# A change to a kernel

A Trainium2 kernel in raw Bass. Each change is traced through the code before it is run; then its result is given, and at the end why.

## The inputs

From the reference program:

~~~python
kernel_name = 'mk_adaln_d1_jaxref_r8_52db2d'
~~~

The reference program's inputs, by name, type and shape:

~~~text
L0_attn_x: float32 [8, 1024, 128]
L0_attn_Wq: float32 [128, 128]
L0_attn_Wk: float32 [128, 128]
L0_attn_Wv: float32 [128, 128]
L0_attn_Wbeta: float32 [128, 16]
L0_attn_b_beta: float32 [16]
L0_attn_Wo: float32 [128, 128]
L0_attn_b_o: float32 [128]
L0_attn_ln_g: float32 [128]
L0_attn_ln_b: float32 [128]
L0_ffn_ln_gamma: float32 [128]
L0_ffn_ln_beta: float32 [128]
L0_ffn_gate_w: float32 [8, 128]
L0_ffn_w1: float32 [8, 256, 128]
L0_ffn_w2: float32 [8, 128, 256]
L0_c: float32 [8, 128]
L0_wmod: float32 [128, 768]
~~~

## The kernel

This version passes the check below. Parts that the changes do not touch are left out, as marked.

~~~python
from contextlib import ExitStack
import concourse.bass as bass
from concourse import mybir
F32 = mybir.dt.float32
F32R = mybir.dt.float32r
U32 = mybir.dt.uint32
ALU = mybir.AluOpType
ACT = mybir.ActivationFunctionType
AX_X = mybir.AxisListType.X
P = 128
TILES = 4
TOK = TILES * P
EPS = 1e-5
GATE_FLOOR = 0.25
EXP_SQUARINGS = 2
SPLIT = (0, 1, 3, 4)
class Group:
    def __init__(self, b, k):
        self.b, self.k = b, k
    def __add__(self, n):
        return Group(self.b, self.k + n)
    def __sub__(self, n):
        return Group(self.b, self.k - n)
    @property
    def slot(self):
        return self.k % 2
    @property
    def number(self):
        return 2 * self.b + self.k
    @property
    def batch(self):
        return self.b + self.k // 2
def exists(group):
    return not isinstance(group.b, int) or group.number >= 0
def nth(group, per, n):
    return (2 * per) * group.b + (per * group.k + n)
def turn(group, by=16):
    return by * group.b + by * (group.k // 2 + 1)
def adaln_moe_kernel(nc, x, cT, wmod, wq, wk, wv, wbeta, b_beta, wo, vectors, gateT,
                     w1T, w2T, out):
    GROUPS = x.shape[0]
    BATCHES = cT.shape[1]
    HEADS = wbeta.shape[1]
    D = P // HEADS
    E = gateT.shape[1]
    assert GROUPS == 2 * BATCHES and E == 8
    with ExitStack() as ctx:
        def sb(name, shape, dt=F32):
            return ctx.enter_context(nc.sbuf_tensor(name, shape, dt))
        def psum(name, shape):
            return ctx.enter_context(nc.psum_tensor(name, shape, F32))
        def sem(name):
            return ctx.enter_context(nc.semaphore(name))
        up_ps = psum("up_ps", [P, 3, TOK])
        down_ps = psum("down_ps", [P, 2, TOK])
        ps0 = psum("ps0", [P, TOK])
        ps1 = psum("ps1", [P, TOK])
        ps2 = psum("ps2", [P, TOK])
        W2_SPLIT = max(SPLIT) + 1
        ident = sb("ident", [P, P])
        minus_half = sb("minus_half", [P, TILES])
# ... lines 62 to 73 left out
        Q, K, V, BETA, OUT = range(5)
# ... lines 75 to 95 left out
        row_cols = sb("row_cols", [P, BATCHES, 4])
        scale_h = sb("scale_h", [P, BATCHES])
        rows = sb("rows", [P, BATCHES, 4, P])
        SCALE_A, SHIFT_A, SCALE_B, SHIFT_B = range(4)
# ... lines 100 to 105 left out
        ln1_nmr = sb("ln1_nmr", [P, TILES])
        n1_tm = sb("n1_tm", [P, TOK])
        h_cm = sb("h_cm", [P, TOK])
        h_hi = sb("h_hi", [P, TOK], F32R)
        h_lo = sb("h_lo", [P, TOK], F32R)
        beta_tanh = sb("beta_tanh", [P, TOK])
        beta_cm = sb("beta_cm", [P, TOK])
        vsum_cm = sb("vsum_cm", [P, TOK])
        kv_cm = sb("kv_cm", [P, TOK])
        state_cm = sb("state_cm", [P, 2, TOK])
        o_cm = sb("o_cm", [P, TOK])
        o_hi = sb("o_hi", [P, TOK], F32R)
        o_lo = sb("o_lo", [P, TOK], F32R)
        z_cm = sb("z_cm", [P, TOK])
        xb_tm = sb("xb_tm", [P, 2, TOK])
        lnz_bn = sb("lnz_bn", [P, TILES, 6])
        lnz_mv = sb("lnz_mv", [P, TILES, 2])
        lnz_ve = sb("lnz_ve", [P, TILES])
        lnz_r = sb("lnz_r", [P, TILES])
        lnz_neg = sb("lnz_neg", [P, TILES])
        lnz_nmr = sb("lnz_nmr", [P, TILES])
        nz_tm = sb("nz_tm", [P, TOK])
        nza_tm = sb("nza_tm", [P, TOK])
        x2_tm = sb("x2_tm", [P, 4 * TOK])
# ... lines 130 to 177 left out
        consts = sem("consts")
# ... lines 179 to 181 left out
        mods_ps_done = sem("mods_ps_done")
        mod_cols_done = sem("mod_cols_done")
        half_b_beta_done = sem("half_b_beta_done")
        attn_split = sem("attn_split")
# ... lines 186 to 202 left out
        n1_done = sem("n1_done")
        n1_turned = sem("n1_turned")
        h_done = sem("h_done")
        h_hi_done = sem("h_hi_done")
        h_lo_done = sem("h_lo_done")
        beta_ps_done = sem("beta_ps_done")
        v_ps_done = sem("v_ps_done")
        k_ps_done = sem("k_ps_done")
        q_ps_done = sem("q_ps_done")
        beta_tanh_done = sem("beta_tanh_done")
        vsum_done = sem("vsum_done")
        beta_done = sem("beta_done")
        kv_done = sem("kv_done")
        scan_done = sem("scan_done")
        o_done = sem("o_done")
# ... lines 218 to 221 left out
        xb_done = sem("xb_done")
        z_turned = sem("z_turned")
        lnz_bn_done = sem("lnz_bn_done")
        lnz_mv_done = sem("lnz_mv_done")
        lnz_ve_done = sem("lnz_ve_done")
        lnz_r_done = sem("lnz_r_done")
        lnz_neg_done = sem("lnz_neg_done")
        lnz_nmr_done = sem("lnz_nmr_done")
        nz_done = sem("nz_done")
        nza_done = sem("nza_done")
        x2_done = sem("x2_done")
# ... lines 233 to 277 left out
        gated_turned = sem("gated_turned")
        out_done = sem("out_done")
        block = ctx.enter_context(nc.Block())
        def run(engine, slot):
            def step(experts, late, early):
                for s in range(E):
                    slot(s, experts, late, early)
            step(None, None, Group(0, 0))
            step(None, Group(0, 0), Group(0, 1))
            for k in range(2):
                step(Group(0, k), Group(0, k + 1), Group(0, k + 2))
            with engine.Fori(1, BATCHES - 2) as b:
                for k in range(2):
                    step(Group(b, k), Group(b, k + 1), Group(b, k + 2))
            for k in range(2):
                step(Group(BATCHES - 2, k), Group(BATCHES - 2, k + 1), Group(BATCHES - 2, k + 2))
            last = BATCHES - 1
            step(Group(last, 0), Group(last, 1), None)
            step(Group(last, 1), None, None)
        def tile(t):
            return slice(t * P, (t + 1) * P)
        def tiles_of(rows):
            return lambda t: rows[:, tile(t)]
        CHUNKS = 2 * E
        UP_BANK = [0, 1, 2] * 5 + [1]
        def chunk_before(c):
            for back in range(1, CHUNKS):
                if UP_BANK[(c - back) % CHUNKS] == UP_BANK[c]:
                    return (c - back) % CHUNKS, int(c < back)
        split_before = [sum(e < n for e in SPLIT) for n in range(E + 1)]
        NS = len(SPLIT)
        def first_of_all(g):
            return isinstance(g.b, int) and g.number == 0
        def has_next(g):
            return not (isinstance(g.b, int) and g.number + 1 >= GROUPS)
        def row_of(which, g, tiles=None):
            batch = g.batch
            if tiles is None:
                start = batch * (4 * P) + which * P
                flat = rows[:].rearrange("p b w c -> p (b w c)")
                return flat[:, start:start + P] if isinstance(start, int) else flat[:, bass.ds(start, P)]
            at = slice(batch, batch + 1) if isinstance(batch, int) else bass.ds(batch, 1)
            return rows[:, at, which, :].broadcast_to([P, TILES, P])
        def batch_col(cols_of_batches, g):
            batch = g.batch
            return cols_of_batches[:, batch:batch + 1] if isinstance(batch, int) \
                else cols_of_batches[:, bass.ds(batch, 1)]
        def x2_of(g, first=0, width=TOK):
            start = (g.batch % 2) * (2 * TOK) + (g.slot * TOK + first)
            return x2_tm[:, start:start + width] if isinstance(start, int) else x2_tm[:, bass.ds(start, width)]
        def settle(engine):
            engine.nop(nofuse=True)
        def by_tile(rows):
            return rows.rearrange("p (t c) -> p t c", t=TILES)
        def row_bank(b):
            return down_ps[:, b % 2, :]
        def gb_of(g):
            return batch_col(gates[:, 1, :], g)
        @block.sync
        def _(sp):
            def load_x(g):
                if exists(g - 2):
                    sp.wait_ge(n1_done, nth(g - 2, 1, 1))
                    settle(sp)
                    sp.wait_ge(xb_done, nth(g - 2, 1, 1))
                settle(sp)
                sp.dma_start(x_tm[:, g.slot, :], x[g.number]).then_inc(x_loaded[g.slot], 16)
# ... lines 345 to 355 left out
            def slot(s, experts, late, early):
                if s == 1 and early and has_next(early) and not first_of_all(early):
                    load_x(early + 1)
                if s == 0 and experts:
                    sp.wait_ge(comb_em_done, nth(experts, 1, 1))
                    settle(sp)
                    if exists(experts - 1):
                        sp.wait_ge(comb_spread, nth(experts - 1, E, E))
                        settle(sp)
                    sp.dma_start(comb_row[0:1, :], comb_em[:]).then_inc(row_loaded, 16)
                if s == 7 and experts and exists(experts - 1):
                    store(experts - 1)
            def store(g):
                sp.wait_ge(out_done, nth(g, 1, 1))
                settle(sp)
                sp.dma_start(out[g.number], out_tm[:, g.slot, :]).then_inc(stored[g.slot], 16)
# ... lines 372 to 376 left out
        def _(pool):
# ... lines 378 to 387 left out
            def rstd(g, mv, mv_done, ve, ve_done, r, r_done, r_used):
                pool.wait_ge(mv_done, nth(g, 1, 1))
                settle(pool)
                nc.gpsimd.tensor_scalar(ve[:], mv[:, :, 1], 1.0, EPS, ALU.mult, ALU.add).then_inc(ve_done, 1)
                pool.wait_ge(ve_done, nth(g, 1, 1))
                if exists(g - 1):
                    pool.wait_ge(r_used, nth(g - 1, 1, 1))
                nc.gpsimd.tensor_tensor(r[:], ve[:], minus_half[:], ALU.pow).then_inc(r_done, 1)
            def shift(g, mv, neg, neg_done, r, r_done, nmr, nmr_done):
                nc.gpsimd.tensor_scalar(neg[:], mv[:, :, 0], -1.0, 0.0, ALU.mult, ALU.add).then_inc(neg_done, 1)
                pool.wait_ge(neg_done, nth(g, 1, 1))
                settle(pool)
                pool.wait_ge(r_done, nth(g, 1, 1))
                nc.gpsimd.tensor_tensor(nmr[:], neg[:], r[:], ALU.mult).then_inc(nmr_done, 1)
            def ln1_scales(g):
                rstd(g, ln1_mv, ln1_mv_done, ln1_ve, ln1_ve_done, ln1_r, ln1_r_done, n1_done)
                shift(g, ln1_mv, ln1_neg, ln1_neg_done, ln1_r, ln1_r_done, ln1_nmr, ln1_nmr_done)
            def spread(g, e):
                if e == 0:
                    pool.wait_ge(row_loaded, nth(g, 16, 16))
                if e >= 4:
                    pool.wait_ge(scaled_done, nth(g, E, e - 3))
                elif exists(g - 1):
                    pool.wait_ge(scaled_done, nth(g - 1, E, e + 5))
                settle(pool)
                nc.gpsimd.partition_broadcast(comb_cm[:, e % 4, :], comb_row[0:1, e * TOK:(e + 1) * TOK], P)\
                    .then_inc(comb_spread, 1)
            def add_expert(g, e):
                pool.wait_ge(scaled_done, nth(g, E, e + 1))
                if e >= 2:
                    pool.wait_ge(sum_done, nth(g, E - 1, e - 1))
                nc.gpsimd.tensor_tensor(sum_cm[:, g.slot, :], sum_cm[:, g.slot, :], scaled_cm[:, e % 2, :], ALU.add)\
                    .then_inc(sum_done, 1)
            def slot(s, experts, late, early):
                if experts and s == 0 and exists(experts - 1):
                    add_expert(experts - 1, E - 1)
                if late:
                    if s == 0:
                        rstd(late, lnz_mv, lnz_mv_done, lnz_ve, lnz_ve_done, lnz_r, lnz_r_done, nz_done)
                        shift(late, lnz_mv, lnz_neg, lnz_neg_done, lnz_r, lnz_r_done, lnz_nmr, lnz_nmr_done)
                    if s == 2:
                        rstd(late, ln2_mv, ln2_mv_done, ln2_ve, ln2_ve_done, ln2_r, ln2_r_done, n2_done)
                        shift(late, ln2_mv, ln2_neg, ln2_neg_done, ln2_r, ln2_r_done, ln2_nmr, ln2_nmr_done)
                if early and s == 1:
                    pool.wait_ge(h_hi_done, nth(early, 1, 1))
                    if exists(early - 1):
                        pool.wait_ge(q_ps_done, nth(early - 1, 1, 1))
                    nc.gpsimd.tensor_tensor(h_lo[:], h_cm[:], h_hi[:].bitcast(F32), ALU.subtract)\
                        .then_inc(h_lo_done, 1)
                if experts:
                    if s == 0:
                        spread(experts, 0)
                    elif s == 1:
                        spread(experts, 1)
                        spread(experts, 2)
                    elif s < 7:
                        spread(experts, s + 1)
                    if s >= 2:
                        add_expert(experts, s - 1)
                if late and s == 4:
                    rstd(late, ln3_mv, ln3_mv_done, ln3_ve, ln3_ve_done, ln3_r, ln3_r_done, logits_scaled)
                if early:
                    if s == (7 if first_of_all(early) else 5):
                        if first_of_all(early):
                            pool.wait_ge(rows_done, 1)
                        elif first_of_all(early - 2):
                            pool.wait_ge(rows_done, BATCHES)
                        if exists(early - 2):
                            pool.wait_ge(x2_done, nth(early - 2, 1, 1))
                        settle(pool)
                        nc.gpsimd.tensor_tensor(by_tile(xb_tm[:, early.slot, :]), by_tile(x_tm[:, early.slot, :]),
                                                row_of(SHIFT_A, early, TILES), ALU.add).then_inc(xb_done, 1)
                    if s == 5 and first_of_all(early):
                        pool.wait_ge(w2_hi_done, 1)
                        nc.gpsimd.tensor_tensor(w2_lo[:], w2[:, 0:W2_SPLIT], w2_hi[:].bitcast(F32), ALU.subtract)\
                            .then_inc(w2_split, 1)
                    if s == 6 and has_next(early):
                        ln1_scales(early + 1)
            ln1_scales(Group(0, 0))
            run(pool, slot)
            add_expert(Group(BATCHES - 1, 1), E - 1)
        @block.scalar
        def _(act):
            act.dma_start(cols[:, 1:6], vectors).then_inc(s_weights["cols"], 16)
            act.dma_start(cols[:, 0:1], b_beta.rearrange("(h o) -> h o", o=1).broadcast_to([HEADS, D]))\
                .then_inc(s_weights["cols"], 16)
            act.dma_start(gate[:], gateT).then_inc(s_weights["gate"], 16)
            act.wait_ge(consts, 5)
            nc.scalar.activation(table_warm[:], minus_half[:], ACT.Gelu)
            act.wait_ge(s_weights["c"], 16)
            nc.scalar.activation(c_tanh[:], c_sb[:], ACT.Tanh, scale=0.5).then_inc(silu_tanh_done, 1)
            def first_norm(g):
                act.wait_ge(ln1_nmr_done, nth(g, 1, 1))
                if exists(g - 1):
                    act.wait_ge(n1_turned, nth(g - 1, 1, 1))
                normalize(n1_tm, tiles_of(x_tm[:, g.slot, :]), ln1_r, ln1_nmr, n1_done)
            def normalize(dst, src, r, nmr, done):
                for t in range(TILES):
                    ins = nc.scalar.activation(dst[:, tile(t)], src(t), ACT.Identity, scale=r[:, t:t + 1],
                                               bias=nmr[:, t:t + 1])
                ins.then_inc(done, 1)
            def gelu(g, e):
                for f in range(2):
                    c = 2 * e + f
                    act.wait_ge(up_done, nth(g, CHUNKS, c + 1))
                    if f == 0:
                        if e >= 2:
                            act.wait_ge(down_done, nth(g, E, e - 1))
                        elif exists(g - 1):
                            act.wait_ge(down_done, nth(g - 1, E, e + 7))
                    if e in SPLIT:
                        nc.scalar.activation(gelu_hi[:, e % 2, f, :], up_ps[:, UP_BANK[c], :], ACT.Gelu)\
                            .then_inc(gelu_hi_done, 1)
                    nc.scalar.activation(gelu_cm[:, e % 2, f, :], up_ps[:, UP_BANK[c], :], ACT.Gelu)\
                        .then_inc(gelu_done, 1)
            def gate_sum(g):
                act.wait_ge(sum_done, nth(g, E - 1, E - 1))
                if exists(g - 1):
                    act.wait_ge(gated_turned, nth(g - 1, 1, 1))
                settle(act)
                nc.scalar.activation(gated_cm[:], sum_cm[:, g.slot, :], ACT.Copy, scale=gb_of(g))\
                    .then_inc(gated_done, 1)
            def copy_rows(b):
                act.wait_ge(rows_ps_done, b + 1)
                nc.scalar.activation(rows[:, b].rearrange("p w c -> p (w c)"), row_bank(b), ACT.Copy)\
                    .then_inc(rows_done, 1)
            def slot(s, experts, late, early):
                if late and first_of_all(late) and s < BATCHES - 1:
                    copy_rows(s + 1)
                if s == 7 and late:
                    act.wait_ge(root_done, nth(late, 1, 1))
                    for n in range(EXP_SQUARINGS):
                        if n:
                            act.wait_ge(squared, nth(late, EXP_SQUARINGS, n))
                        elif exists(late - 1):
                            act.wait_ge(exp_sum_done, nth(late - 1, 1, 1))
                        nc.scalar.activation(powers[:, n + 1], powers[:, n], ACT.Square).then_inc(squared, 1)
                if experts and s == 0:
                    act.wait_ge(comb_turned, nth(experts, 1, 1))
                    if exists(experts - 1):
                        act.wait_ge(row_loaded, nth(experts - 1, 16, 16))
                    nc.scalar.activation(comb_em[:], ps2[0:E * TILES, 0:P], ACT.Copy).then_inc(comb_em_done, 1)
                if experts and s < 7:
                    gelu(experts, s + 1)
                if s == 7 and late:
                    gelu(late, 0)
                if late and s == 1:
                    act.wait_ge(lnz_nmr_done, nth(late, 1, 1))
                    if exists(late - 1):
                        act.wait_ge(nza_done, nth(late - 1, 1, 1))
                    normalize(nz_tm, tiles_of(ps0), lnz_r, lnz_nmr, nz_done)
                if late and s == 3:
                    act.wait_ge(ln2_nmr_done, nth(late, 1, 1))
                    if exists(late - 1):
                        act.wait_ge(n2c_done, nth(late - 1, 1, 1))
                    settle(act)
                    normalize(n2_tm, lambda t: x2_of(late, t * P, P), ln2_r, ln2_nmr, n2_done)
                if early and s == 7 and has_next(early):
                    first_norm(early + 1)
                if s == 5 and experts and exists(experts - 1):
                    gate_sum(experts - 1)
                if early:
                    if s == 0:
                        act.wait_ge(n1_turned, nth(early, 1, 1))
                        if first_of_all(early):
                            act.wait_ge(mod_cols_done, 1)
                        if exists(early - 1):
                            act.wait_ge(z_done, nth(early - 1, 1, 1))
                        settle(act)
                        nc.scalar.activation(h_cm[:], ps1[:], ACT.Identity, scale=batch_col(scale_h[:], early),
                                             bias=batch_col(mods[:, 0, :], early)).then_inc(h_done, 1)
                        act.wait_ge(h_done, nth(early, 1, 1))
                        if exists(early - 1):
                            act.wait_ge(q_ps_done, nth(early - 1, 1, 1))
                        nc.scalar.activation(h_hi[:], h_cm[:], ACT.Copy).then_inc(h_hi_done, 1)
                        if first_of_all(early):
                            act.wait_ge(s_weights["w1"], 16)
                            nc.scalar.activation(w1_hi[:], w1[:], ACT.Copy).then_inc(w1_hi_done, 1)
                    if s == 2:
                        act.wait_ge(beta_ps_done, nth(early, 1, 1))
                        if first_of_all(early):
                            act.wait_ge(half_b_beta_done, 1)
                        if exists(early - 1):
                            act.wait_ge(beta_done, nth(early - 1, 1, 1))
                        nc.scalar.activation(beta_tanh[:], ps1[:], ACT.Tanh, scale=0.5, bias=half_b_beta[:])\
                            .then_inc(beta_tanh_done, 1)
                        act.wait_ge(beta_tanh_done, nth(early, 1, 1))
                        if exists(early - 1):
                            act.wait_ge(scan_done, nth(early - 1, 1, 1))
                        nc.scalar.activation(beta_cm[:], beta_tanh[:], ACT.Identity, scale=0.5, bias=half[:])\
                            .then_inc(beta_done, 1)
                        act.wait_ge(v_ps_done, nth(early, 1, 1))
                        if exists(early - 1):
                            act.wait_ge(kv_done, nth(early - 1, 1, 1))
                        nc.scalar.activation(vsum_cm[:], ps0[:], ACT.Copy).then_inc(vsum_done, 1)
                        if first_of_all(early):
                            act.wait_ge(s_weights["w2"], 16)
                            nc.scalar.activation(w2_hi[:], w2[:, 0:W2_SPLIT], ACT.Copy).then_inc(w2_hi_done, 1)
                    if s == 5:
                        act.wait_ge(o_done, nth(early, 1, 1))
                        if exists(early - 1):
                            act.wait_ge(out_ps_done, nth(early - 1, 1, 1))
                        nc.scalar.activation(o_hi[:], o_cm[:], ACT.Copy).then_inc(o_hi_done, 1)
                        if first_of_all(early):
                            copy_rows(0)
                if late:
                    if s == 4:
                        act.wait_ge(h2_turned, nth(late, 1, 1))
                        if exists(late - 2):
                            act.wait_ge(up_done, nth(late - 2, CHUNKS, CHUNKS))
                        nc.scalar.activation(h2_hi[:, late.slot, :], ps2[:], ACT.Copy).then_inc(h2_hi_done, 1)
                    if s == 6:
                        act.wait_ge(below_done, nth(late, 1, 1))
                        if exists(late - 1):
                            act.wait_ge(root_done, nth(late - 1, 1, 1))
                        nc.scalar.activation(exp_tanh[:], below[:], ACT.Tanh, scale=0.5 / 2 ** EXP_SQUARINGS)\
                            .then_inc(exp_tanh_done, 1)
            first_norm(Group(0, 0))
            run(act, slot)
            gate_sum(Group(BATCHES - 1, 1))
        @block.vector
        def _(dve):
            done = [0]
            def then(ins):
                done[0] += 1
                ins.then_inc(setup_step, 1)
                dve.wait_ge(setup_step, done[0])
            def first_stats(g):
                dve.wait_ge(x_loaded[g.slot], turn(g))
                stats(g, tiles_of(x_tm[:, g.slot, :]), ln1_bn, ln1_bn_done, ln1_mv, ln1_mv_done, ln1_nmr_done)
            def stats(g, src, bn, bn_done, mv, mv_done, mv_used):
                settle(dve)
                for t in range(TILES):
                    ins = nc.vector.bn_stats(bn[:, t, :], src(t))
                ins.then_inc(bn_done, 1)
                dve.wait_ge(bn_done, nth(g, 1, 1))
                if exists(g - 1):
                    dve.wait_ge(mv_used, nth(g - 1, 1, 1))
                settle(dve)
                for t in range(TILES):
                    ins = nc.vector.bn_aggr(mv[:, t, :], bn[:, t, :])
                ins.then_inc(mv_done, 1)
            first_stats(Group(0, 0))
            dve.wait_ge(silu_tanh_done, 1)
            then(nc.vector.tensor_scalar(c_sig[:], c_tanh[:], 0.5, 0.5, ALU.mult, ALU.add))
# ... lines 633 to 635 left out
            def by_head(row):
                return row.rearrange("p (h d) -> p h d", h=HEADS)
            def repeated(row):
                return row.rearrange("p (h o) -> p h o", o=1).broadcast_to([P, HEADS, D])
            dve.wait_ge(s_weights["wbeta"], 16)
            nc.vector.tensor_copy(by_head(attn_w[:, BETA, :]), repeated(wbeta_sb[:]))
            dve.wait_ge(s_weights["wv"], 16)
            nc.vector.tensor_reduce(head_sums[:, 0, :], by_head(wv_sb[:]), AX_X, ALU.add)
            dve.wait_ge(mods_ps_done, 1)
            nc.vector.tensor_copy(mods[:, 0, :], ps0[:, 0:BATCHES])
            nc.vector.tensor_scalar(scale_h[:], ps0[:, BATCHES:2 * BATCHES], 1.0, None, ALU.add)\
                .then_inc(mod_cols_done, 1)
            dve.wait_ge(s_weights["wq"], 16)
            then(nc.vector.tensor_reduce(head_sums[:, 1, :], by_head(wq_sb[:]), AX_X, ALU.add))
# ... lines 650 to 673 left out
            def scale_expert(g, e):
                dve.wait_ge(down_done, nth(g, E, e + 1))
                dve.wait_ge(comb_spread, nth(g, E, e + 1))
                if e == 0:
                    if exists(g - 2):
                        dve.wait_ge(gated_done, nth(g - 2, 1, 1))
                    dst = sum_cm[:, g.slot, :]
                else:
                    if e >= 3:
                        dve.wait_ge(sum_done, nth(g, E - 1, e - 2))
                    elif exists(g - 1):
                        dve.wait_ge(sum_done, nth(g - 1, E - 1, 6 if e == 2 else 7))
                    dst = scaled_cm[:, e % 2, :]
                nc.vector.tensor_tensor(dst, down_ps[:, e % 2, :], comb_cm[:, e % 4, :], ALU.mult)\
                    .then_inc(scaled_done, 1)
            def gelu_low(g, e):
                dve.wait_ge(gelu_done, nth(g, CHUNKS, 2 * e + 2))
                dve.wait_ge(gelu_hi_done, nth(g, 2 * NS, 2 * split_before[e] + 2))
                nc.vector.tensor_tensor(gelu_lo[:, e % 2], gelu_cm[:, e % 2], gelu_hi[:, e % 2].bitcast(F32),
                                        ALU.subtract).then_inc(gelu_lo_done, 1)
            def add_residual(g):
                dve.wait_ge(gated_turned, nth(g, 1, 1))
                if exists(g - 2):
                    dve.wait_ge(stored[g.slot], turn(g - 2))
                nc.vector.tensor_tensor(out_tm[:, g.slot, :], ps0[:], x2_of(g), ALU.add)\
                    .then_inc(out_done, 1)
            def early_work(s, early):
                if s == 4:
                    dve.wait_ge(k_ps_done, nth(early, 1, 1))
                    dve.wait_ge(vsum_done, nth(early, 1, 1))
                    nc.vector.tensor_tensor(kv_cm[:], ps1[:], vsum_cm[:], ALU.mult).then_inc(kv_done, 1)
                    dve.wait_ge(beta_done, nth(early, 1, 1))
                    dve.wait_ge(kv_done, nth(early, 1, 1))
                    if exists(early - 2):
                        dve.wait_ge(o_done, nth(early - 2, 1, 1))
                    start = 0.0 if early.slot == 0 else state_cm[:, 0, TOK - 1:TOK]
                    nc.vector.tensor_tensor_scan(state_cm[:, early.slot, :], beta_cm[:], kv_cm[:], start,
                                                 ALU.mult, ALU.add).then_inc(scan_done, 1)
                    dve.wait_ge(scan_done, nth(early, 1, 1))
                    dve.wait_ge(q_ps_done, nth(early, 1, 1))
                    if exists(early - 1):
                        dve.wait_ge(o_lo_done, nth(early - 1, 1, 1))
                    nc.vector.tensor_tensor(o_cm[:], ps0[:], state_cm[:, early.slot, :], ALU.mult)\
                        .then_inc(o_done, 1)
                if s == 5:
                    dve.wait_ge(o_hi_done, nth(early, 1, 1))
                    nc.vector.tensor_tensor(o_lo[:], o_cm[:], o_hi[:].bitcast(F32), ALU.subtract)\
                        .then_inc(o_lo_done, 1)
                if s == 2 and first_of_all(early):
                    dve.wait_ge(w1_hi_done, 1)
                    nc.vector.tensor_tensor(w1_lo[:], w1[:], w1_hi[:].bitcast(F32), ALU.subtract)\
                        .then_inc(w1_split, 1)
                if s == 7:
                    dve.wait_ge(out_ps_done, nth(early, 1, 1))
                    if exists(early - 1):
                        dve.wait_ge(z_turned, nth(early - 1, 1, 1))
                    nc.vector.scalar_tensor_tensor(out=z_cm[:], in0=ps1[:], scalar=cols[:, 1:2], in1=h_cm[:],
                                                   op0=ALU.add, op1=ALU.add).then_inc(z_done, 1)
                if s == 7 and first_of_all(early):
                    dve.wait_ge(gate_ps_done, 1)
                    then(nc.vector.tensor_tensor(gate_mid[:], gate_gamma[:], ps2[:, 0:E], ALU.subtract))
                    nc.vector.tensor_copy(gate_bias[:], ps2[:, E:2 * E])
                    then(nc.vector.tensor_copy(gate_split_w[:, 0, :], gate_mid[:]))
                    nc.vector.tensor_tensor(gate_split_w[:, 1, :], gate_mid[:], gate_split_w[:, 0, :].bitcast(F32),
                                            ALU.subtract).then_inc(gate_split, 1)
            def late_work(s, late):
                if s == 0:
                    dve.wait_ge(z_turned, nth(late, 1, 1))
                    stats(late, tiles_of(ps0), lnz_bn, lnz_bn_done, lnz_mv, lnz_mv_done, lnz_nmr_done)
                if s == 1:
                    dve.wait_ge(nz_done, nth(late, 1, 1))
                    if not exists(late - 1):
                        dve.wait_ge(rows_done, 1)
                    elif first_of_all(late - 1):
                        dve.wait_ge(rows_done, BATCHES)
                    nc.vector.tensor_tensor(by_tile(nza_tm[:]), by_tile(nz_tm[:]), row_of(SCALE_A, late, TILES),
                                            ALU.mult).then_inc(nza_done, 1)
                    dve.wait_ge(nza_done, nth(late, 1, 1))
                    dve.wait_ge(xb_done, nth(late, 1, 1))
                    nc.vector.tensor_tensor(x2_of(late), nza_tm[:], xb_tm[:, late.slot, :], ALU.add)\
                        .then_inc(x2_done, 1)
                if s == 2:
                    dve.wait_ge(x2_done, nth(late, 1, 1))
                    stats(late, lambda t: x2_of(late, t * P, P), ln2_bn, ln2_bn_done, ln2_mv, ln2_mv_done, ln2_nmr_done)
                if s == 3:
                    dve.wait_ge(n2_done, nth(late, 1, 1))
                    nc.vector.tensor_tensor(by_tile(n2c_tm[:]), by_tile(n2_tm[:]), row_of(SCALE_B, late, TILES),
                                            ALU.mult).then_inc(n2c_done, 1)
                    dve.wait_ge(n2c_done, nth(late, 1, 1))
                    if exists(late - 1):
                        dve.wait_ge(h2_turned, nth(late - 1, 1, 1))
                    nc.vector.tensor_tensor(by_tile(h2_tm[:]), by_tile(n2c_tm[:]), row_of(SHIFT_B, late, TILES),
                                            ALU.add).then_inc(h2_done, 1)
                    dve.wait_ge(h2_done, nth(late, 1, 1))
                    stats(late, tiles_of(h2_tm), ln3_bn, ln3_bn_done, ln3_mv, ln3_mv_done, ln3_ve_done)
                if s == 6:
                    dve.wait_ge(logits_ps_done, nth(late, 1, 1))
# ... lines 771 to 807 left out
                    nc.vector.scalar_tensor_tensor(out=powers[:, 0], in0=exp_tanh[:], scalar=1.0, in1=exp_rec[:],
                                                   op0=ALU.add, op1=ALU.mult).then_inc(root_done, 1)
                if s == 7:
                    dve.wait_ge(squared, nth(late, EXP_SQUARINGS, EXP_SQUARINGS))
                    dve.wait_ge(chosen_done, nth(late, 1, 1))
                    nc.vector.tensor_reduce(exp_sum[:], powers[:, EXP_SQUARINGS], AX_X, ALU.add)\
                        .then_inc(exp_sum_done, 1)
                    nc.vector.tensor_tensor(exp_chosen[:], powers[:, EXP_SQUARINGS], chosen[:], ALU.mult)\
                        .then_inc(exp_chosen_done, 1)
                    dve.wait_ge(exp_sum_done, nth(late, 1, 1))
                    nc.vector.reciprocal(exp_sum_rec[:], exp_sum[:]).then_inc(exp_sum_rec_done, 1)
                    dve.wait_ge(exp_sum_rec_done, nth(late, 1, 1))
                    dve.wait_ge(exp_chosen_done, nth(late, 1, 1))
                    if exists(late - 1):
                        dve.wait_ge(comb_turned, nth(late - 1, 1, 1))
                    nc.vector.tensor_tensor(comb_tm[:].rearrange("p e t -> p t e"), exp_chosen[:],
                                            exp_sum_rec[:].rearrange("p (t o) -> p t o", o=1)
                                            .broadcast_to([P, TILES, E]), ALU.mult).then_inc(comb_done, 1)
            def slot(s, experts, late, early):
                if s == (4 if late and first_of_all(late) else 5) and late:
                    dve.wait_ge(h2_hi_done, nth(late, 1, 1))
                    nc.vector.tensor_tensor(h2_lo[:, late.slot, :], ps2[:], h2_hi[:, late.slot, :].bitcast(F32),
                                            ALU.subtract).then_inc(h2_lo_done, 1)
                if experts:
                    if s:
                        scale_expert(experts, s - 1)
                    elif exists(experts - 1):
                        scale_expert(experts - 1, E - 1)
                if early and s == 6 and has_next(early) and not first_of_all(early - 1):
                    first_stats(early + 1)
                if late:
                    late_work(s, late)
                if s == 7 and experts and exists(experts - 1):
                    add_residual(experts - 1)
                if early and s == 6 and first_of_all(early - 1):
                    first_stats(early + 1)
                if early:
                    early_work(s, early)
                if experts and s < 7 and s + 1 in SPLIT:
                    gelu_low(experts, s + 1)
                if late and s == 7 and 0 in SPLIT:
                    gelu_low(late, 0)
            run(dve, slot)
            scale_expert(Group(BATCHES - 1, 1), E - 1)
            add_residual(Group(BATCHES - 1, 1))
        @block.tensor
        def _(pe):
            pe.wait_ge(s_weights["wmod"], 16)
            pe.wait_ge(silu_done, 1)
            for n in range(6):
                ins = nc.tensor.matmul((ps0 if n < 2 else ps2)[:, n * BATCHES:(n + 1) * BATCHES], wmod_sb[:, n * P:(n + 1) * P], silu_c[:],
                                       start=True, stop=True)
                if n in (1, 5):
                    ins.then_inc(mods_ps_done, 1)
            def product(dst, w_hi, w_lo, x_hi, x_lo):
                nc.tensor.matmul(dst, w_hi, x_hi, start=True, stop=False)
                nc.tensor.matmul(dst, w_lo, x_hi, start=False, stop=False)
                return nc.tensor.matmul(dst, w_hi, x_lo, start=False, stop=True)
            def turn_tiles(dst, src):
                for t in range(TILES):
                    ins = nc.tensor.transpose(dst[:, tile(t)], src[:, tile(t)], ident[:])
                return ins
            def project(dst, which, x_hi, x_lo):
                return product(dst, attn_hi[:, which, :], attn_lo[:, which, :], x_hi[:], x_lo[:])
            def up(g, e):
                if e == 0:
                    pe.wait_ge(h2_hi_done, nth(g, 1, 1))
                    pe.wait_ge(h2_lo_done, nth(g, 1, 1))
                for f in range(2):
                    c = 2 * e + f
                    before, back = chunk_before(c)
                    if exists(g - back):
                        pe.wait_ge(gelu_done, nth(g - back, CHUNKS, before + 1))
                    w = slice(c * P, (c + 1) * P)
                    product(up_ps[:, UP_BANK[c], :], w1_hi[:, w], w1_lo[:, w],
                            h2_hi[:, g.slot, :], h2_lo[:, g.slot, :]).then_inc(up_done, 1)
            def down(g, e):
# ... lines 885 to 888 left out
                dst = down_ps[:, e % 2, :]
                if e in SPLIT:
                    for f in range(2):
                        pe.wait_ge(gelu_hi_done, nth(g, 2 * NS, 2 * split_before[e] + f + 1))
# ... lines 893 to 903 left out
            def turn_gated(g):
                pe.wait_ge(gated_done, nth(g, 1, 1))
                turn_tiles(ps0, gated_cm).then_inc(gated_turned, 1)
            def make_rows(b):
                if b == 0:
                    pe.wait_ge(row_cols_done, 1)
                if b >= 2:
                    pe.wait_ge(rows_done, b - 1)
                for j in range(4):
                    ins = nc.tensor.matmul(row_bank(b)[:, j * P:(j + 1) * P],
                                           row_cols[:, b, j:j + 1].broadcast_to([P, P]), ident[:],
                                           start=True, stop=True)
                ins.then_inc(rows_ps_done, 1)
            def slot(s, experts, late, early):
                if late and first_of_all(late) and s < BATCHES - 1:
                    make_rows(s + 1)
                if experts and s < 7:
                    up(experts, s + 1)
                if s == 0 and experts:
                    pe.wait_ge(comb_done, nth(experts, 1, 1))
                    nc.tensor.transpose(ps2[0:E * TILES, 0:P], comb_tm[:].rearrange("p e t -> p (e t)"), ident[:])\
                        .then_inc(comb_turned, 1)
                if s == 6 and late:
                    if not exists(late - 1):
                        pe.wait_ge(gate_split, 1)
                    pe.wait_ge(h2_lo_done, nth(late, 1, 1))
                    for t in range(TILES):
                        both = ps2[:, 2 * t * E:2 * (t + 1) * E]
                        nc.tensor.matmul(both, h2_hi[:, late.slot, tile(t)],
                                         gate_split_w[:].rearrange("p w e -> p (w e)"), start=True, stop=False)
                        ins = nc.tensor.matmul(both[:, 0:E], h2_lo[:, late.slot, tile(t)], gate_split_w[:, 0, :],
                                               start=False, stop=True)
                    ins.then_inc(logits_ps_done, 1)
                if s == 7 and late:
                    if not exists(late - 1):
                        pe.wait_ge(w1_split, 1)
                    up(late, 0)
                if s == 0 and late:
                    pe.wait_ge(z_done, nth(late, 1, 1))
                    turn_tiles(ps0, z_cm).then_inc(z_turned, 1)
                if s == 0 and early:
                    pe.wait_ge(n1_done, nth(early, 1, 1))
                    if not exists(early - 1):
                        pe.wait_ge(consts, 5)
                    turn_tiles(ps1, n1_tm).then_inc(n1_turned, 1)
                if s == 6:
                    if experts and exists(experts - 1):
                        if early:
                            pe.wait_ge(o_done, nth(early, 1, 1))
                        turn_gated(experts - 1)
                    if early:
                        pe.wait_ge(o_hi_done, nth(early, 1, 1))
                        pe.wait_ge(o_lo_done, nth(early, 1, 1))
                        pe.wait_ge(kv_done, nth(early, 1, 1))
                        project(ps1[:], OUT, o_hi, o_lo).then_inc(out_ps_done, 1)
                if experts:
                    if s == 0 and not exists(experts - 1):
                        pe.wait_ge(w2_split, 1)
                        pe.wait_ge(rows_done, BATCHES)
                    down(experts, s)
                if s == 4 and late:
                    pe.wait_ge(h2_done, nth(late, 1, 1))
                    if exists(late - 1):
                        pe.wait_ge(comb_em_done, nth(late - 1, 1, 1))
                    else:
                        pe.wait_ge(gate_split, 1)
                    turn_tiles(ps2, h2_tm).then_inc(h2_turned, 1)
                if s == 2 and early:
                    if not exists(early - 1):
                        pe.wait_ge(attn_split, 1)
                    pe.wait_ge(h_hi_done, nth(early, 1, 1))
                    pe.wait_ge(h_lo_done, nth(early, 1, 1))
                    project(ps1[:], BETA, h_hi, h_lo).then_inc(beta_ps_done, 1)
                    if late:
                        pe.wait_ge(nz_done, nth(late, 1, 1))
                    project(ps0[:], V, h_hi, h_lo).then_inc(v_ps_done, 1)
                if s == 3 and early:
                    pe.wait_ge(beta_tanh_done, nth(early, 1, 1))
                    project(ps1[:], K, h_hi, h_lo).then_inc(k_ps_done, 1)
                    pe.wait_ge(vsum_done, nth(early, 1, 1))
                    project(ps0[:], Q, h_hi, h_lo).then_inc(q_ps_done, 1)
                    if first_of_all(early):
                        make_rows(0)
                        pe.wait_ge(gate_gamma_done, 1)
                        nc.tensor.matmul(ps2[:, 0:E], mean_w[:], gate_gamma[:], start=True, stop=True)
                        nc.tensor.matmul(ps2[:, E:2 * E], cols[:, 3:4].broadcast_to([P, P]), gate[:],
                                         start=True, stop=True).then_inc(gate_ps_done, 1)
            run(pe, slot)
            turn_gated(Group(BATCHES - 1, 1))
def kernel(**inputs):
    import numpy as np
    import concourse.bacc as bacc
    from concourse import mybir as mb
    from concourse.bass_utils import run_bass_kernel_spmd
    def a(name):
        return np.asarray(inputs["L0_" + name])
    x = a("attn_x")
    B, S, C = x.shape
    groups = B * S // TOK
    E, F, _ = a("ffn_w1").shape
    arrays = {
        "x": x.reshape(groups, TILES, P, C).transpose(0, 2, 1, 3).reshape(groups, P, TOK),
        "cT": a("c").T,
        "wmod": a("wmod"),
# ... lines 1008 to 1016 left out
    args = [nc.dram_tensor("in_" + n, v.shape, mb.dt.from_np(v.dtype), kind="ExternalInput").ap()
            for n, v in arrays.items()]
    out = nc.dram_tensor("out", (groups, P, TOK), mb.dt.float32, kind="ExternalOutput").ap()
# ... lines 1020 to 1024 left out
~~~

## The check

Each version is built for the chip and then run in the instruction-level simulator with its race detector on. The run must end, and the outputs must be finite and agree with the reference within bounds. A version can fail by a data race, a semaphore race, a deadlock, NaN or inf, wrong values, a read of memory that it has not written, or a refusal by the build. The simulator fills memory that was never written with NaN and refuses most reads of bytes that still belong to an earlier tile. The race detector takes semaphore waits and drains, with what follows from them, as order. Queue order serves between TensorE's matmuls and transposes, except in the row-tile case below; on another engine it does not order a compute instruction's write after an earlier compute instruction's read, whatever the distance. It also counts as data races, when nothing orders them, two engines on one PSUM bank and 32-partition quadrant, reads included; two matmuls from different row tiles of one tiling mode into one bank and quadrant; and two Pool instructions in which different Q7 cores both read or both write the same 16 partitions, the cores being counted from each operand's start partition. A wait on an engine's compute instruction covers its earlier compute instructions. Most reads of SBUF or PSUM bytes last written under another tensor's name are refused, padding included.

## Change 1, to the kernel above

~~~diff
--- before.py
+++ after.py
@@ -13,7 +13,7 @@
 EPS = 1e-5
 GATE_FLOOR = 0.25
 EXP_SQUARINGS = 2
-SPLIT = (0, 1, 3, 4)
+SPLIT = (0, 1, 4)
 class Group:
     def __init__(self, b, k):
         self.b, self.k = b, k
@@ -447,6 +447,8 @@
                 if late and s == 4:
                     rstd(late, ln3_mv, ln3_mv_done, ln3_ve, ln3_ve_done, ln3_r, ln3_r_done, logits_scaled)
                 if early:
+                    if s == 4 and has_next(early):
+                        ln1_scales(early + 1)
                     if s == (7 if first_of_all(early) else 5):
                         if first_of_all(early):
                             pool.wait_ge(rows_done, 1)
@@ -461,8 +463,6 @@
                         pool.wait_ge(w2_hi_done, 1)
                         nc.gpsimd.tensor_tensor(w2_lo[:], w2[:, 0:W2_SPLIT], w2_hi[:].bitcast(F32), ALU.subtract)\
                             .then_inc(w2_split, 1)
-                    if s == 6 and has_next(early):
-                        ln1_scales(early + 1)
             ln1_scales(Group(0, 0))
             run(pool, slot)
             add_expert(Group(BATCHES - 1, 1), E - 1)
@@ -535,14 +535,14 @@
                     act.wait_ge(lnz_nmr_done, nth(late, 1, 1))
                     if exists(late - 1):
                         act.wait_ge(nza_done, nth(late - 1, 1, 1))
-                    normalize(nz_tm, tiles_of(ps0), lnz_r, lnz_nmr, nz_done)
+                    normalize(nz_tm, tiles_of(ps1), lnz_r, lnz_nmr, nz_done)
                 if late and s == 3:
                     act.wait_ge(ln2_nmr_done, nth(late, 1, 1))
                     if exists(late - 1):
                         act.wait_ge(n2c_done, nth(late - 1, 1, 1))
                     settle(act)
                     normalize(n2_tm, lambda t: x2_of(late, t * P, P), ln2_r, ln2_nmr, n2_done)
-                if early and s == 7 and has_next(early):
+                if early and s == 6 and has_next(early):
                     first_norm(early + 1)
                 if s == 5 and experts and exists(experts - 1):
                     gate_sum(experts - 1)
@@ -554,7 +554,7 @@
                         if exists(early - 1):
                             act.wait_ge(z_done, nth(early - 1, 1, 1))
                         settle(act)
-                        nc.scalar.activation(h_cm[:], ps1[:], ACT.Identity, scale=batch_col(scale_h[:], early),
+                        nc.scalar.activation(h_cm[:], ps0[:], ACT.Identity, scale=batch_col(scale_h[:], early),
                                              bias=batch_col(mods[:, 0, :], early)).then_inc(h_done, 1)
                         act.wait_ge(h_done, nth(early, 1, 1))
                         if exists(early - 1):
@@ -564,6 +564,10 @@
                             act.wait_ge(s_weights["w1"], 16)
                             nc.scalar.activation(w1_hi[:], w1[:], ACT.Copy).then_inc(w1_hi_done, 1)
                     if s == 2:
+                        act.wait_ge(v_ps_done, nth(early, 1, 1))
+                        if exists(early - 1):
+                            act.wait_ge(kv_done, nth(early - 1, 1, 1))
+                        nc.scalar.activation(vsum_cm[:], ps0[:], ACT.Copy).then_inc(vsum_done, 1)
                         act.wait_ge(beta_ps_done, nth(early, 1, 1))
                         if first_of_all(early):
                             act.wait_ge(half_b_beta_done, 1)
@@ -576,10 +580,6 @@
                             act.wait_ge(scan_done, nth(early - 1, 1, 1))
                         nc.scalar.activation(beta_cm[:], beta_tanh[:], ACT.Identity, scale=0.5, bias=half[:])\
                             .then_inc(beta_done, 1)
-                        act.wait_ge(v_ps_done, nth(early, 1, 1))
-                        if exists(early - 1):
-                            act.wait_ge(kv_done, nth(early - 1, 1, 1))
-                        nc.scalar.activation(vsum_cm[:], ps0[:], ACT.Copy).then_inc(vsum_done, 1)
                         if first_of_all(early):
                             act.wait_ge(s_weights["w2"], 16)
                             nc.scalar.activation(w2_hi[:], w2[:, 0:W2_SPLIT], ACT.Copy).then_inc(w2_hi_done, 1)
@@ -739,7 +739,7 @@
             def late_work(s, late):
                 if s == 0:
                     dve.wait_ge(z_turned, nth(late, 1, 1))
-                    stats(late, tiles_of(ps0), lnz_bn, lnz_bn_done, lnz_mv, lnz_mv_done, lnz_nmr_done)
+                    stats(late, tiles_of(ps1), lnz_bn, lnz_bn_done, lnz_mv, lnz_mv_done, lnz_nmr_done)
                 if s == 1:
                     dve.wait_ge(nz_done, nth(late, 1, 1))
                     if not exists(late - 1):
@@ -833,16 +833,14 @@
                         scale_expert(experts, s - 1)
                     elif exists(experts - 1):
                         scale_expert(experts - 1, E - 1)
-                if early and s == 6 and has_next(early) and not first_of_all(early - 1):
+                if early and s == 3 and has_next(early):
                     first_stats(early + 1)
                 if late:
                     late_work(s, late)
+                if early:
+                    early_work(s, early)
                 if s == 7 and experts and exists(experts - 1):
                     add_residual(experts - 1)
-                if early and s == 6 and first_of_all(early - 1):
-                    first_stats(early + 1)
-                if early:
-                    early_work(s, early)
                 if experts and s < 7 and s + 1 in SPLIT:
                     gelu_low(experts, s + 1)
                 if late and s == 7 and 0 in SPLIT:
@@ -940,12 +938,14 @@
                     up(late, 0)
                 if s == 0 and late:
                     pe.wait_ge(z_done, nth(late, 1, 1))
-                    turn_tiles(ps0, z_cm).then_inc(z_turned, 1)
+                    turn_tiles(ps1, z_cm).then_inc(z_turned, 1)
                 if s == 0 and early:
                     pe.wait_ge(n1_done, nth(early, 1, 1))
                     if not exists(early - 1):
                         pe.wait_ge(consts, 5)
-                    turn_tiles(ps1, n1_tm).then_inc(n1_turned, 1)
+                    if experts and exists(experts - 2):
+                        pe.wait_ge(out_done, nth(experts - 2, 1, 1))
+                    turn_tiles(ps0, n1_tm).then_inc(n1_turned, 1)
                 if s == 6:
                     if experts and exists(experts - 1):
                         if early:
@@ -973,10 +973,10 @@
                         pe.wait_ge(attn_split, 1)
                     pe.wait_ge(h_hi_done, nth(early, 1, 1))
                     pe.wait_ge(h_lo_done, nth(early, 1, 1))
-                    project(ps1[:], BETA, h_hi, h_lo).then_inc(beta_ps_done, 1)
+                    project(ps0[:], V, h_hi, h_lo).then_inc(v_ps_done, 1)
                     if late:
                         pe.wait_ge(nz_done, nth(late, 1, 1))
-                    project(ps0[:], V, h_hi, h_lo).then_inc(v_ps_done, 1)
+                    project(ps1[:], BETA, h_hi, h_lo).then_inc(beta_ps_done, 1)
                 if s == 3 and early:
                     pe.wait_ge(beta_tanh_done, nth(early, 1, 1))
                     project(ps1[:], K, h_hi, h_lo).then_inc(k_ps_done, 1)
~~~

### Trace

**Step 1. Hunks in order.**
1. `SPLIT` drops expert 3: `NS` 4→3, `split_before`, `gelu_hi_done` counts, `gelu_lo`.
2. Pool: `ln1_scales(early + 1)` moves from s=6 to s=4.
3. ACT: `normalize(nz_tm, ...)` reads `ps1` instead of `ps0`; `first_norm(early + 1)` moves from s=7 to s=6.
4. ACT: `h_cm` is read from `ps0` instead of `ps1`.
5. ACT s=2: the `vsum_cm` copy comes before the beta work.
6. DVE: the z statistics read `ps1`.
7. DVE: `first_stats(early + 1)` is at s=3 for every group; `early_work` comes before `add_residual`.
8. PE: z transposes into `ps1`, n1 transposes into `ps0`, with a new `out_done` wait.
9. PE s=2: V into `ps0` first, then `nz_done`, then BETA into `ps1`.

**Step 2. SPLIT.** `W2_SPLIT` stays 5, and `split_before` becomes 0,1,2,2,2,3,3,3,3, so a group makes 6 `gelu_hi` increments. Expert 4 waits 2·2+2 = 6 of group 0; expert 0 of group 1 waits 6+2 = 8. The ACT counts agree: (0,1,4)×2.
Is slot reuse safe? Expert 4 uses slot 0, and `gelu` waits `down_done(g, E, 3)`, past expert 0's and expert 2's products. For e=0 of the next group the wait is `e + 7` = 7 of the previous one, past expert 4. The unsplit branch of `down` is partly left out; expert 3 joins the experts that already take it. Closed as far as printed.

**Step 3. Earlier statistics.** In step 0, DVE s=3 runs `first_stats(1)`. `ln1_bn` is overwritten after `bn_aggr` of group 0 read it. DVE queue order does not order that, but `then(...)` in setup waits on later DVE instructions, which covers the read. In later steps, `kv_done` of s=4 in the step before does the same. `ln1_mv` is protected by `ln1_nmr_done(g - 1)`.
`x_loaded` for group 2 is issued at SP s=1 of step 1 and needs `xb_done` of group 0, given by Pool at s=7 of step 0. In a middle trip it needs `xb_done(early - 1)`, from Pool s=5 one step earlier. No cycle.

**Step 4. Pool s=4 and ACT s=6.** Pool waits `ln1_mv_done(early + 1)` from DVE s=3. Before that it needs `add_expert(experts, 3)`, hence DVE s=4, hence PE `down(3)` at s=3 and ACT's gelu at s=2. None needs ACT s=6. `ln1_r` is overwritten after `n1_done(early)`, given in the previous step. At ACT s=6, `n1_turned(early)` comes from PE s=0 of the same step, so `n1_tm` is free. Closed.

**Step 5. ps1 in a middle step.** OUT at s=6 is read by DVE for `z_cm`; PE then waits `z_done(late)` and transposes z into `ps1`. DVE statistics and ACT `nz` read it. BETA waits `nz_done(late)`; ACT reached that through `lnz_nmr_done`, which follows the statistics. `beta_tanh_done` guards K, and `kv_done` guards OUT. Closed.

**Step 6. ps0 in a middle step.** `turn_gated(experts - 1)` at s=6 is read by `add_residual` at s=7. `add_residual` now follows the z instruction, so `z_done` no longer covers it; the new line `pe.wait_ge(out_done, nth(experts - 2, 1, 1))` does, since experts has advanced by one. n1 is then read by `h_cm`; V waits `h_hi_done`, which ACT issues after `h_done`. Q waits `vsum_done`; `turn_gated` waits `o_done(early)`.
In the last two steps there is no n1 transpose and so no such wait. `turn_gated(experts - 1)` waits `gated_done`, behind `sum_done`, behind `scaled_done` of `scale_expert(experts - 1, 7)`, which DVE issues at s=0 after the preceding `add_residual`. That wait covers it. Closed.

**Step 7. s=2 order.** PE gives V, then BETA; ACT waits `v_ps_done`, then `beta_ps_done`. PE's `nz_done(late)` comes from ACT s=1. No cycle. DVE's new s=7 order needs `out_ps_done` from PE s=6, also acyclic.

**Step 8. ps0 on the first trip.** What was in `ps0` before step 0? PE setup writes it: `(ps0 if n < 2 else ps2)[:, n * BATCHES:...]`, increment `mods_ps_done`. DVE then reads it twice, in `nc.vector.tensor_copy(mods[:, 0, :], ps0[:, 0:BATCHES])` and in the `scale_h` instruction, which increments `mod_cols_done`.
Step 0 has `experts` None and `late` None. PE's next work at s=0 is: `pe.wait_ge(n1_done, 1)`, `pe.wait_ge(consts, 5)`, then `turn_tiles(ps0, n1_tm)`. The new `out_done` wait is skipped because `experts` is None.

Does `n1_done` = 1 follow DVE's reads? ACT issues it after `ln1_nmr_done` = 1 from Pool, which follows `ln1_mv_done` = 1 from DVE's `first_stats(Group(0, 0))`. That call stands before the reads of `ps0` in DVE's queue; a wait on it covers earlier DVE work only. ACT's `mod_cols_done` wait comes later, with `h_cm`, and itself needs `n1_turned`, after the overwrite.
Does `consts` order it? ACT waits `consts, 5` before its tanh of c, on which the mods product depends through `silu_tanh_done`; those five increments therefore cannot require the mods reads. `attn_split` is waited on only at s=2.
Pool's setup before `ln1_scales(Group(0, 0))` is left out, but no printed line gives it a wait on `mod_cols_done`.

DVE also waits for the `wbeta` and `wv` loads before reading, so PE can well transpose first. The transpose writes all 512 columns of the bank, the mods columns included. The removed arrangement put n1 in `ps1` and first rewrote `ps0` with V, after `h_hi_done`, behind ACT's `mod_cols_done` wait. Moving n1 loses that protection for group 0.

The Trainium skill's PSUM page says that a TensorE write and a VectorE read of one bank and quadrant at once raise an error, and that nothing arbitrates. Here the bytes overlap too.

**Step 9. Verdict.** Steady-state and tail uses of `ps0` and `ps1` are ordered. The first transpose of group 0 into `ps0` and DVE's reads of the modulation columns have no order between them. This absence is a matter of semaphores and holds on every schedule. Corrupted `mods` and `scale_h`, hence wrong values, would be a consequence on schedules where PE goes first. The forecast is a data race on the `ps0` bank at the start.

Verdict before the run: it fails with a data race (chance of passing: 5 in 100).

### Result

The version failed with a data race.

~~~text
PsumBankConflict: PSUM bank conflict (core 0): PE WRITE(ps0) and the earlier DVE READ(ps0) both use PSUM bank 5, partitions 0-31, and nothing orders them: the earlier instruction is DVE instruction #15 and engine PE is only synchronized with DVE instructions through #10.
Prior Instruction I-2081 : DVE TensorScalarPtr out=[dt.float32@scale_h_set:[[8, 128], [1, 8]]] in=[dt.float32@ps0_set+8:[[512, 128], [1, 8]], 1] op0=AluOpType.add reverse0=False op1=AluOpType.bypass reverse1=False apply_transpose=False is_tensor_scalar_addr=False is_scalar_tensor_tensor=False is_tensor_tensor_scan=False negate_second_output=False  update:S[mod_cols_done]++1
Current Instruction I-3659 :  PE Matmult wait:S[consts]>=5 out=[dt.float32@ps0_set:[[512, 128], [1, 128]]] in=[dt.float32@ident_set:[[128, 128], [1, 128]], dt.float32@n1_tm_set:[[512, 128], [1, 128]]] start_tensor_calc=True stop_tensor_calc=True is_transpose=True tile_size=(128, 128) tile_position=(0, 0) 
~~~

## Trying a fix

Step 8 found it: PE I-3659, `turn_tiles(ps0, n1_tm)`, overwrites bank 5 unordered after DVE #15, I-2081, the `scale_h` read; PE is synchronized with DVE only through #10. A repair can make group 0's transpose wait for `mod_cols_done` = 1, covering both reads.

~~~diff
--- before.py
+++ after.py
@@ -944,4 +944,5 @@
                     if not exists(early - 1):
                         pe.wait_ge(consts, 5)
+                        pe.wait_ge(mod_cols_done, 1)
                     if experts and exists(experts - 2):
                         pe.wait_ge(out_done, nth(experts - 2, 1, 1))
~~~

The increment sits on the `scale_h` instruction, so the wait covers it and the earlier `mods` copy before any n1 tile reaches `ps0`. DVE needs only `silu_tanh_done`, weight loads and `mods_ps_done` there among printed lines, all ahead of the transpose, so no cycle appears. No count changes. Later groups keep their traced order; the remaining risk is a second fault in left-out setup or in the moved statistics. Chance of passing: 91 in 100.

The patched version passed the check.

The run confirms that the added wait orders both setup reads before group 0's transpose, and it shows no second fault; the patched version was not run on a chip. The patch cures the fault and gives up only PE's head start there. The forecast's "DVE needs only" list is short: `first_stats(Group(0, 0))` also waits on `x_loaded`, and `then` on `setup_step`. No hunk was tested alone.

## Why change 1 failed

Two engines on one PSUM bank and quadrant need an order between them, reads included; the check's description says so. In the passing kernel n1 went to `ps1`, and the first write to `ps0` after setup, V, waited `h_hi_done`, behind ACT's `mod_cols_done` wait.

A chip is at risk: the Trainium skill's PSUM page says colliding accesses are not arbitrated and give wrong data, and a transpose that lands first overwrites columns 0 to 15, which hold the modulation columns (not run).

The trace in hindsight. The forecast was right, and step 8, which decided it, holds. The result settles that step's doubt about Pool's left-out setup and `consts`: neither orders the `scale_h` read before PE. Step 2 rested partly on the left-out part of `down`. Step 8 named only the statistics as DVE work behind PE; PE's `silu_done` wait likely accounts for the last of the ten instructions. The patched version leaves every access checked in steps 2 to 7 as it is.

To carry over. When a change moves a tile to another PSUM bank, check on the first trip every setup access that another engine makes to that bank, reads and writes alike: a semaphore produced by an earlier instruction of that engine does not order accesses which it issues later.
